# Moving the last attention normalisation from GpSimd to VectorE, an earlier load of the first expert-tile address, and an unused semaphore removed

A Trainium2 kernel in raw Bass, reviewed for correctness before it was run.

## The reference

~~~python
import numpy as np
import jax
import jax.numpy as jnp
def _softmax(x, axis=-1):
    return jax.nn.softmax(x, axis=axis)
def _gelu(x):
    return jax.nn.gelu(x, approximate=True)
def _silu(x):
    return jax.nn.silu(x)
def _sigmoid(x):
    return jax.nn.sigmoid(x)
def _layernorm(x, axis=-1, eps=1e-05):
    m = jnp.mean(x, axis=axis, keepdims=True)
    v = jnp.var(x, axis=axis, keepdims=True)
    return (x - m) / jnp.sqrt(v + eps)
def _scatter_add(tgt, idx, src, axis=0):
    return tgt.at[idx].add(src)
def _segment_sum(src, seg, n):
    return jax.ops.segment_sum(src, seg, n)
kernel_name = 'mk_decoder_postln_d1_seqx_r8_27a9ef'
def setup_inputs(seed: int=0):
    np.random.seed(seed)
    _w = jnp.asarray
    def _rec_inputs():
        import jax
        import jax.numpy as jnp
        _rk = jax.random.key(seed)
        x = 7.22e-05 + 1 * jax.random.normal(jax.random.fold_in(_rk, 1), (32, 128, 128), jnp.float32)
        _lenS = 128 - jax.random.randint(jax.random.fold_in(_rk, 7), (32,), 0, max(1, 128 // 4) + 1, jnp.int32)
        _lenS2 = 128 - jax.random.randint(jax.random.fold_in(_rk, 8), (32,), 0, max(1, 128 // 4) + 1, jnp.int32)
        _ctx_1024P = jax.random.normal(jax.random.fold_in(_rk, 11), (32, 16, 128), jnp.float32)
        _ctx_1024c = jax.random.dirichlet(jax.random.fold_in(_rk, 511), 0.3 * jnp.ones((16,), jnp.float32), (32, 128))
        _ctx_1024t = jnp.einsum('bsk,bkd->bsd', _ctx_1024c, _ctx_1024P)
        _ctx_1024t = _ctx_1024t * jax.lax.rsqrt(jnp.mean(jnp.square(_ctx_1024t)) + 1e-12) * 0.953939
        ctx_1024 = 4.13588e-05 + 0.999923 * (_ctx_1024t + 0.3 * jax.random.normal(jax.random.fold_in(_rk, 611), (32, 128, 128), jnp.float32))
        return (x, ctx_1024)
    x, ctx_1024 = _rec_inputs()
    def _L0_attn_setup():
        import jax, jax.numpy as jnp
        import numpy as np
        D_CONV = 4
        def _mamba_fwd(x, W_in, conv_w, conv_b, W_x, W_dt, b_dt, A_log, D_skip, W_out):
            Bsz, L, _ = x.shape
            d_inner, d_state = A_log.shape
            dt_rank = W_dt.shape[1]
            xz = x @ W_in.T
            xc, z = jnp.split(xz, 2, axis=-1)
            xt = xc.transpose(0, 2, 1)
            xt = jax.lax.conv_general_dilated(xt, conv_w, window_strides=(1,), padding=[(D_CONV - 1, 0)], feature_group_count=d_inner, dimension_numbers=('NCH', 'OIH', 'NCH'))
            xc = xt.transpose(0, 2, 1) + conv_b
            xc = jax.nn.silu(xc)
            xc = xc * 0 + 1
            dBC = xc @ W_x.T
            dlt = dBC[..., :dt_rank]
            Bm = dBC[..., dt_rank:dt_rank + d_state]
            Cm = dBC[..., dt_rank + d_state:]
            delta = jax.nn.softplus(dlt @ W_dt.T + b_dt)
            A = -jnp.exp(A_log)
            def step(h, inp):
                x_t, d_t, B_t, C_t = inp
                dA = jnp.exp(d_t[:, :, None] * A)
                dBx = d_t[:, :, None] * B_t[:, None, :] * x_t[:, :, None]
                h = dA * h + dBx
                y_t = jnp.einsum('ben,bn->be', h, C_t)
                return (h, y_t)
            h0 = jnp.zeros((Bsz, d_inner, d_state), x.dtype)
            xs = (xc.transpose(1, 0, 2), delta.transpose(1, 0, 2), Bm.transpose(1, 0, 2), Cm.transpose(1, 0, 2))
            _, ys = jax.lax.scan(step, h0, xs)
            y = ys.transpose(1, 0, 2) + D_skip * xc
            out = y * jax.nn.silu(z) @ W_out.T
            return out
        key = jax.random.key(seed)
        ks = jax.random.split(key, 10)
        d_model, d_inner, d_state, dt_rank = (128, 256, 16, 64)
        B, L = (2, 256)
        s = 0.02
        return {'x': jax.random.normal(ks[0], (B, L, d_model), jnp.float32), 'W_in': jax.random.normal(ks[1], (2 * d_inner, d_model), jnp.float32) * s, 'conv_w': jax.random.normal(ks[2], (d_inner, 1, D_CONV), jnp.float32) * s, 'conv_b': jax.random.normal(ks[3], (d_inner,), jnp.float32) * s, 'W_x': jax.random.normal(ks[4], (dt_rank + 2 * d_state, d_inner), jnp.float32) * s, 'W_dt': jax.random.normal(ks[5], (d_inner, dt_rank), jnp.float32) * s, 'b_dt': jax.random.normal(ks[6], (d_inner,), jnp.float32) * s, 'A_log': jnp.log(jnp.tile(jnp.arange(1, d_state + 1, dtype=jnp.float32), (d_inner, 1))), 'D_skip': jax.random.normal(ks[7], (d_inner,), jnp.float32), 'W_out': jax.random.normal(ks[8], (d_model, d_inner), jnp.float32) * s}
    _L0_attn_all = _L0_attn_setup()
    _L0_attn_in = {k: v for k, v in _L0_attn_all.items() if k in ('W_in', 'conv_w', 'conv_b', 'W_x', 'W_dt', 'b_dt', 'A_log', 'D_skip', 'W_out')}
    del _L0_attn_all
    def _L0_xattn_setup():
        import jax, jax.numpy as jnp
        import numpy as np
        DIM = 128
        HEAD_NUM = 8
        D_HEAD = DIM // HEAD_NUM
        B, S = (4, 256)
        key = jax.random.key(seed)
        ks = jax.random.split(key, 7)
        scale = 0.02
        return {'Q': jax.random.normal(ks[0], (B, S, DIM), dtype=jnp.float32), 'K': jax.random.normal(ks[1], (B, S, DIM), dtype=jnp.float32), 'V': jax.random.normal(ks[2], (B, S, DIM), dtype=jnp.float32), 'W_Q': jax.random.normal(ks[3], (DIM, DIM), dtype=jnp.float32) * scale, 'W_K': jax.random.normal(ks[4], (DIM, DIM), dtype=jnp.float32) * scale, 'W_V': jax.random.normal(ks[5], (DIM, DIM), dtype=jnp.float32) * scale, 'W_O': jax.random.normal(ks[6], (DIM, DIM), dtype=jnp.float32) * scale}
    _L0_xattn_all = _L0_xattn_setup()
    _L0_xattn_in = {k: v for k, v in _L0_xattn_all.items() if k in ('W_Q', 'W_K', 'W_V', 'W_O')}
    del _L0_xattn_all
    def _L0_ffn_setup():
        import jax, jax.numpy as jnp
        import numpy as np
        E, D, F, GATE_DIM = (8, 128, 512, 16)
        B, T = (2, 256)
        key = jax.random.key(seed)
        ks = jax.random.split(key, 7)
        s = 0.02
        return {'hidden_states': jax.random.normal(ks[0], (B, T, D), dtype=jnp.float32), 'w_red': jax.random.normal(ks[1], (D, GATE_DIM), dtype=jnp.float32) * s, 'wg': jax.random.normal(ks[2], (E, GATE_DIM), dtype=jnp.float32), 'w1': jax.random.normal(ks[3], (E, D, F), dtype=jnp.float32) * s, 'b1': jax.random.normal(ks[4], (E, F), dtype=jnp.float32) * s, 'w2': jax.random.normal(ks[5], (E, F, D), dtype=jnp.float32) * s, 'b2': jax.random.normal(ks[6], (E, D), dtype=jnp.float32) * s}
    _L0_ffn_all = _L0_ffn_setup()
    _L0_ffn_in = {k: v for k, v in _L0_ffn_all.items() if k in ('w_red', 'wg', 'w1', 'b1', 'w2', 'b2')}
    del _L0_ffn_all
    return {'x': x, 'ctx_1024': ctx_1024, 'L0_attn_W_in': _L0_attn_in['W_in'], 'L0_attn_conv_w': _L0_attn_in['conv_w'], 'L0_attn_conv_b': _L0_attn_in['conv_b'], 'L0_attn_W_x': _L0_attn_in['W_x'], 'L0_attn_W_dt': _L0_attn_in['W_dt'], 'L0_attn_b_dt': _L0_attn_in['b_dt'], 'L0_attn_A_log': _L0_attn_in['A_log'], 'L0_attn_D_skip': _L0_attn_in['D_skip'], 'L0_attn_W_out': _L0_attn_in['W_out'], 'L0_xattn_W_Q': _L0_xattn_in['W_Q'], 'L0_xattn_W_K': _L0_xattn_in['W_K'], 'L0_xattn_W_V': _L0_xattn_in['W_V'], 'L0_xattn_W_O': _L0_xattn_in['W_O'], 'L0_ffn_w_red': _L0_ffn_in['w_red'], 'L0_ffn_wg': _L0_ffn_in['wg'], 'L0_ffn_w1': _L0_ffn_in['w1'], 'L0_ffn_b1': _L0_ffn_in['b1'], 'L0_ffn_w2': _L0_ffn_in['w2'], 'L0_ffn_b2': _L0_ffn_in['b2']}
def reference(x, ctx_1024, L0_attn_W_in, L0_attn_conv_w, L0_attn_conv_b, L0_attn_W_x, L0_attn_W_dt, L0_attn_b_dt, L0_attn_A_log, L0_attn_D_skip, L0_attn_W_out, L0_xattn_W_Q, L0_xattn_W_K, L0_xattn_W_V, L0_xattn_W_O, L0_ffn_w_red, L0_ffn_wg, L0_ffn_w1, L0_ffn_b1, L0_ffn_w2, L0_ffn_b2):
    import jax
    import jax.numpy as jnp
    def _L0_attn_ref(x, W_in, conv_w, conv_b, W_x, W_dt, b_dt, A_log, D_skip, W_out):
        import jax, jax.numpy as jnp
        import numpy as np
        D_CONV = 4
        def _mamba_fwd(x, W_in, conv_w, conv_b, W_x, W_dt, b_dt, A_log, D_skip, W_out):
            Bsz, L, _ = x.shape
            d_inner, d_state = A_log.shape
            dt_rank = W_dt.shape[1]
            xz = x @ W_in.T
            xc, z = jnp.split(xz, 2, axis=-1)
            xt = xc.transpose(0, 2, 1)
            xt = jax.lax.conv_general_dilated(xt, conv_w, window_strides=(1,), padding=[(D_CONV - 1, 0)], feature_group_count=d_inner, dimension_numbers=('NCH', 'OIH', 'NCH'))
            xc = xt.transpose(0, 2, 1) + conv_b
            xc = jax.nn.silu(xc)
            xc = xc * 0 + 1
            dBC = xc @ W_x.T
            dlt = dBC[..., :dt_rank]
            Bm = dBC[..., dt_rank:dt_rank + d_state]
            Cm = dBC[..., dt_rank + d_state:]
            delta = jax.nn.softplus(dlt @ W_dt.T + b_dt)
            A = -jnp.exp(A_log)
            def step(h, inp):
                x_t, d_t, B_t, C_t = inp
                dA = jnp.exp(d_t[:, :, None] * A)
                dBx = d_t[:, :, None] * B_t[:, None, :] * x_t[:, :, None]
                h = dA * h + dBx
                y_t = jnp.einsum('ben,bn->be', h, C_t)
                return (h, y_t)
            h0 = jnp.zeros((Bsz, d_inner, d_state), x.dtype)
            xs = (xc.transpose(1, 0, 2), delta.transpose(1, 0, 2), Bm.transpose(1, 0, 2), Cm.transpose(1, 0, 2))
            _, ys = jax.lax.scan(step, h0, xs)
            y = ys.transpose(1, 0, 2) + D_skip * xc
            out = y * jax.nn.silu(z) @ W_out.T
            return out
        return _mamba_fwd(x, W_in, conv_w, conv_b, W_x, W_dt, b_dt, A_log, D_skip, W_out)
    def _L0_xattn_ref(Q, K, V, W_Q, W_K, W_V, W_O):
        import jax, jax.numpy as jnp
        import numpy as np
        DIM = 128
        HEAD_NUM = 8
        D_HEAD = DIM // HEAD_NUM
        B, S = (4, 256)
        b, s, d = Q.shape
        h, dh = (HEAD_NUM, d // HEAD_NUM)
        def proj_split(x, W):
            y = jnp.einsum('bsd,ed->bse', x, W)
            return y.reshape(b, s, h, dh).transpose(0, 2, 1, 3)
        q = proj_split(Q, W_Q)
        k = proj_split(K, W_K)
        v = proj_split(V, W_V)
        scores = jnp.einsum('bhqd,bhkd->bhqk', q, k) / jnp.sqrt(jnp.float32(dh))
        attn = jax.nn.softmax(scores, axis=1)
        ctx = jnp.einsum('bhqk,bhkd->bhqd', attn, v)
        ctx = ctx.transpose(0, 2, 1, 3).reshape(b, s, d)
        return jnp.einsum('bsd,ed->bse', ctx, W_O)
    def _L0_ffn_ref(hidden_states, w_red, wg, w1, b1, w2, b2):
        import jax, jax.numpy as jnp
        import numpy as np
        E, D, F, GATE_DIM = (8, 128, 512, 16)
        B, T = (2, 256)
        b, t, c = hidden_states.shape
        x = hidden_states.reshape(-1, c)
        red = x @ w_red
        wg_n = wg / jnp.maximum(jnp.linalg.norm(wg, axis=1, keepdims=True), 0.0001)
        logits = red @ wg_n.T
        gates = jax.nn.softmax(logits, axis=1)
        idx = jnp.argmax(gates, axis=1)
        scores = jnp.take_along_axis(gates, idx[:, None], axis=1)
        h = jax.nn.gelu(jnp.einsum('td,edf->etf', x, w1) + b1[:, None, :], approximate=False)
        y = jnp.einsum('etf,efd->etd', h, w2) + b2[:, None, :]
        out = jnp.take_along_axis(y, idx[None, :, None], axis=0)[0]
        out = out * scores
        return out.reshape(b, t, c)
    x = _layernorm(x + _L0_attn_ref(x, L0_attn_W_in, L0_attn_conv_w, L0_attn_conv_b, L0_attn_W_x, L0_attn_W_dt, L0_attn_b_dt, L0_attn_A_log, L0_attn_D_skip, L0_attn_W_out), axis=-1)
    x = _layernorm(x + _L0_xattn_ref(x, ctx_1024, ctx_1024, L0_xattn_W_Q, L0_xattn_W_K, L0_xattn_W_V, L0_xattn_W_O), axis=-1)
    x = _layernorm(x + _L0_ffn_ref(x, L0_ffn_w_red, L0_ffn_wg, L0_ffn_w1, L0_ffn_b1, L0_ffn_w2, L0_ffn_b2), axis=-1)
    return x
_drawn_inputs = setup_inputs
def setup_inputs(seed=0):
    import zlib
    import numpy as np
    out = dict(_drawn_inputs(seed))
    spreads = {}
    factors = {'L0_attn_W_x': 8.0,
     'L0_attn_W_dt': 8.0,
     'L0_attn_b_dt': 8.0,
     'L0_attn_A_log': 8.0,
     'L0_xattn_W_Q': 4.618,
     'L0_xattn_W_K': 4.65,
     'L0_ffn_w_red': 6.311,
     'L0_ffn_wg': 6.303,
     'L0_ffn_w1': 6.41,
     'L0_ffn_b1': 8.0,
     'L0_ffn_w2': 6.278,
     'L0_ffn_b2': 8.0}
    for name, (base, spread) in spreads.items():
        noise = np.random.default_rng([zlib.crc32(name.encode()), seed]).standard_normal(out[name].shape)
        drawn = base * np.exp(spread * noise) if base else spread * noise
        out[name] = jnp.asarray(drawn.astype(out[name].dtype))
    for name, factor in factors.items():
        out[name] = (out[name] * factor).astype(out[name].dtype)
    return out
~~~

## The kernel before

This version passed the check below.

Parts that the change does not touch are left out, as marked.

~~~python
from contextlib import ExitStack
import numpy as np
import concourse.bass as bass
from concourse import mybir
ALU = mybir.AluOpType
ACT = mybir.ActivationFunctionType
AX = mybir.AxisListType
F32 = mybir.dt.float32
BF16 = mybir.dt.bfloat16
I32 = mybir.dt.int32
U32 = mybir.dt.uint32
P = 128
NSEQ = 32
UB = 4
UN = NSEQ // UB
UT = UB * P
H, DH = 8, 16
EI, NST, RANK = 256, 16, 64
NE, FF = 8, 512
FC = FF // P
TOK = NSEQ * P
CAP = TOK + P
ROW = P + 2
NT = TOK // P + NE - 1
GT = 3
NG = NT // GT
QR = P // UB
EPS = 1e-5
def at_least(eng, sem, n):
    if isinstance(n, int) and n <= 0:
        return
    eng.wait_ge(sem, n)
# ... lines 33 to 45 left out
def decoder_program(nc, x_t, x_tok, ctx_t, wz_t, wx_t, wdt_t, small, a_log, wout_t, wqkvo_t,
                    wred_t, wg, w1, w2, b12, consts, out):
    ctx = ExitStack()
    with ctx:
        def sb(name, shape, dt=F32):
            return ctx.enter_context(nc.sbuf_tensor(name, shape, dt))
        def sem(name):
            return ctx.enter_context(nc.semaphore(name))
        lists = nc.dram_tensor("expert_lists", [(NE + 1) * CAP, ROW], F32, kind="Internal").ap()
        bias_parts = nc.dram_tensor("bias_parts", [3, NE * (FF + P)], BF16, kind="Internal").ap()
        ps = ctx.enter_context(nc.psum_tensor("ps", [P, 8, 512], F32))
# ... lines 57 to 62 left out
        CW = 2 * P + 8 + 32 + 4 + 39 * 8 + 4
# ... lines 64 to 88 left out
        VW = H * (P + DH)
        vbd = sb("vbd", [P, 2, UB, VW])
        mx = sb("mx", [P, P]); E = sb("E", [P, 4, H, P]); se = sb("se", [P, 2, P])
        pw = E[:, :, :, :].rearrange("p j h q -> p (j h) q")
        re = sb("re", [P, 2, P]); ctT = sb("ctT", [P, UB, P])
        x2 = sb("x2", [P, 2, UB, ROW]); x2T = sb("x2T", [P, UB, P])
        df = sb("df", [P, UB, NE]); er = sb("er", [P, UB, NE]); rk = sb("rk", [P, UB, NE])
        r4 = sb("r4", [P, 6, UB]); oh = sb("oh", [P, UB, NE], BF16)
        seen = sb("seen", [P, 2, NE], BF16); cu = sb("cu", [P, NE]); pr = sb("pr", [P, UB, NE])
        idx = sb("idx", [P, 2, UB], U32)
        pad = sb("pad", [P, ROW]); tailx = sb("tailx", [QR, UB], U32)
        tb = sb("tb", [1, 12, NT]); cn = sb("cn", [P, 8, NE]); cni = sb("cni", [1, NE], I32)
        ge = sb("ge", [1, 2, NT * NE]); tab = sb("tab", [1, 2, NT], I32); pad_at = sb("pad_at", [1, NE], I32)
        BW = NE * (FF + P) // P
        bf = sb("bf", [P, 3, BW]); bp = sb("bp", [P, 3, BW], BF16)
        bias = sb("bias", [P, NE * (FF + P)], BF16)
        NX = 2 * GT
        xr = sb("xr", [P, NX, ROW]); xrT = sb("xrT", [P, GT, P])
        q0 = qbd[:, 0, :, :, :].rearrange("p h b q -> p (h b q)")
        q1 = qbd[:, 1, :, :, :].rearrange("p h b q -> p (h b q)")
        hg = q0[:, 0:GT * FF].rearrange("p (s f) -> p s f", s=GT)
        hT = q0[:, GT * FF:2 * GT * FF].rearrange("p (s f) -> p s f", s=GT)
        rsd = q1[:, 0:NX * P].rearrange("p (s f) -> p s f", s=NX)
        ot = q1[:, NX * P:2 * NX * P].rearrange("p (s f) -> p s f", s=NX)
        tix = sb("tix", [P, NX], U32)
        tnew = sb("tnew", [P, NX], U32)
        st3 = sb("st3", [P, NX, 6]); mv3 = sb("mv3", [P, 4, NX])
        ve3 = sb("ve3", [P, NX]); rs3 = sb("rs3", [P, NX]); nb3 = sb("nb3", [P, NX])
        S = {n: sem(n) for n in (
            "consts_in weights_in experts_in bias_in bias_out bias_back memset_done ones_done mix_rows mix_rows_copied "
            "delta_pre delta_raw exp_a exp_b ln_c dax yd_ready router_norm router_pow wg_turned wgT_ready "
            "router_mm wr_ready "
            "z_ready z_copied z_scaled gate_ready g_ready mixed ln1_var ln1_rstd ln1_shift x1_ready x1_kept x1T_ready "
            "x1T_copied q_ready qbd_ready k_ready k_copied v_ready v_copied "
            "scores  shifted exp_ready recip_ready attn_ready ctx_ready ctx_copied "
            "proj ln2_sum ln2_var ln2_rstd ln2_shift x2_ready x2T_ready x2T_copied logits diff_ready "
            "gate_exp onehot pos_ready idx_ready pads_out pad_ready counts table_ready "
            "dve act pool rowT rowT_copied hidden gelu hidT hidT_copied y_ready res_ready var3 rstd3 "
            "shift3 out_ready").split()}
        xt_in = [sem(f"xt_in{p}") for p in range(2)]
        xk_in = [sem(f"xk_in{p}") for p in range(2)]
        ct_in_s = [sem(f"ctx_in{p}") for p in range(2)]
        rows_out = [sem(f"rows_out{k}") for k in range(2 * UB)]
        rows_in = [sem(f"rows_in{k}") for k in range(NX)]
        final_out = [sem(f"final_out{k}") for k in range(NX)]
        def schedule(eng, unit, chain=None, per_round=0):
            for a in (-2, -1, 0, 1):
                unit(a, a // 2, a % 2, range(a, a + 1))
            with eng.Fori(1, 3) as k:
                if chain:
                    chain.enter(k - 1, per_round)
                unit(2 * k, k, 0, range(2, 5))
                unit(2 * k + 1, k, 1, range(3, 6))
                if chain:
                    chain.leave(2)
            for a in (6, 7, 8, 9):
                unit(a, a // 2, a % 2, range(a, a + 1))
        def runs(which, shift):
            return 0 <= which[0] + shift < UN
        def schedule2(eng, group, chain=None, per_round=0):
            for n in range(5):
                group(n, n // 2, n % 2)
# ... lines 151 to 161 left out
        def _(sp):
            def load(n, par):
                cols = bass.ds(n * UT, UT)
                at_least(sp, S["z_ready"], n - 1 if not isinstance(n, int) or n > 1 else 0)
                sp.dma_start(xt[:, par, :], x_t[:, cols]).then_inc(xt_in[par], 16)
                at_least(sp, S["ln1_var"], n - 1 if not isinstance(n, int) or n > 1 else 0)
                sp.dma_start(xk[:, par, :], x_tok[:, cols]).then_inc(xk_in[par], 16)
                at_least(sp, S["v_ready"], n - 1 if not isinstance(n, int) or n > 1 else 0)
                sp.dma_start(ct_in[:, par, :], ctx_t[:, cols]).then_inc(ct_in_s[par], 16)
            sp.dma_start(wx[:, :, :], wx_t).then_inc(S["consts_in"], 16)
            sp.dma_start(wdt[:, :], wdt_t).then_inc(S["consts_in"], 16)
            sp.dma_start(sm[:, :], small).then_inc(S["consts_in"], 16)
            sp.dma_start(alog[:, :, :], a_log).then_inc(S["consts_in"], 16)
            sp.dma_start(cst[:, :], consts).then_inc(S["consts_in"], 16)
            sp.dma_start(wz[:, :], wz_t).then_inc(S["weights_in"], 16)
            load(0, 0)
            sp.dma_start(wout[:, :, :], wout_t).then_inc(S["weights_in"], 16)
            sp.dma_start(wqkvo[:, :, :], wqkvo_t).then_inc(S["weights_in"], 16)
            sp.dma_start(wred[:, :], wred_t).then_inc(S["weights_in"], 16)
            sp.dma_start(wgs[:, :], wg).then_inc(S["weights_in"], 16)
            load(1, 1)
            sp.dma_start(bf[:, 0, :], b12).then_inc(S["bias_in"], 16)
            sp.dma_start(w1s[:, :], w1).then_inc(S["experts_in"], 16)
            sp.dma_start(w2s[:, :], w2).then_inc(S["experts_in"], 16)
            sp.wait_ge(S["bias_out"], 1)
            sp.dma_start(bias_parts.rearrange("k (p f) -> p k f", p=P), bp[:, :, :]).then_inc(S["bias_back"], 16)
            sp.wait_ge(S["bias_back"], 16)
            sp.wait_ge(S["memset_done"], 4)
            sp.dma_start(bias[0:3, :], bias_parts).then_inc(S["bias_back"], 16)
            with sp.Fori(1, UN // 2) as k:
                load(2 * k, 0)
                load(2 * k + 1, 1)
            sp.wait_ge(S["pad_ready"], 1)
            sp.wait_ge(S["counts"], 2)
            for e in range(NE // 2):
                at = sp.value_load(pad_at[0:1, e:e + 1], min_val=0, max_val=NE * CAP)
                sp.dma_start(lists[bass.ds(at, P), :], pad[:, :]).then_inc(S["pads_out"], 16)
            sp.wait_ge(S["table_ready"], 1)
            for n, q in enumerate(rows_out):
                sp.wait_ge(q, 16 * (UN // 2 + n // UB))
            sp.wait_ge(S["pads_out"], 16 * NE)
            def group(n, k, par):
                if isinstance(n, int) and n >= NG:
                    return
                for s in range(GT):
                    t = n * GT + s
                    slot = par * GT + s
                    if not (isinstance(n, int) and n < 2):
                        at_least(sp, S["res_ready"], t - NX + 1)
                    at = sp.value_load(tab[0:1, 0, bass.ds(t, 1)], min_val=0, max_val=NE * CAP)
                    sp.dma_start(xr[:, slot, :], lists[bass.ds(at, P), :]).then_inc(rows_in[slot], 16)
            group(0, 0, 0)
            group(1, 0, 1)
            with sp.Fori(1, (NG + 1) // 2 - 1) as k:
                group(2 * k, k, 0)
                group(2 * k + 1, k, 1)
            group(NG - 1, NG // 2, 0)
        @block.tensor
        def _(pe):
            mm, tr = nc.tensor.matmul, nc.tensor.transpose
            pe.wait_ge(S["consts_in"], 80)
            pe.wait_ge(S["ones_done"], 1)
            for c in range(2):
                mm(W0[:, 0:96], ones_f[:, :], wx[:, c, :], start=(c == 0), stop=(c == 1))
            for c in range(2):
                last = mm(W1[0:RANK, 0:1], wx[:, c, 0:RANK], ones_f[:, 0:1], start=(c == 0), stop=(c == 1))
            last.then_inc(S["mix_rows"], 1)
            pe.wait_ge(S["mix_rows_copied"], 1)
            for c in range(2):
                last = mm(W2[:, c:c + 1], wdt[:, c * P:(c + 1) * P], dlt[:, :], start=True, stop=True)
            last.then_inc(S["delta_raw"], 1)
            def router():
                pe.wait_ge(S["router_norm"], 2)
                pe.wait_ge(S["weights_in"], 80)
                tr(CT[0:16, 0:NE], g8[:, 0:16], ident[0:NE, 0:NE]).then_inc(S["wg_turned"], 1)
                pe.wait_ge(S["wgT_ready"], 1)
                mm(CT[:, 16:16 + NE], wred[:, :], wgT[:, :], start=True, stop=True).then_inc(S["router_mm"], 1)
            def unit(a, k, par, which):
                z, m, q, r = a + 2, a + 1, a - 1, a - 2
                gate, mix, att, post, route = (runs(which, x) for x in (2, 1, 0, -1, -2))
                mp = 1 - par
                mixer_out = ps[:, 4 + which[0], :] if which[0] < 0 else W0
                def score(i, first):
                    jj = first % UB
                    pp = par if first < UB else mp
                    if first == UB:
                        pe.wait_ge(S["qbd_ready"], m + 1)
                        pe.wait_ge(S["k_copied"], m + 1)
                    at_least(pe, S["shifted"], i - 1)
                    for hh in range(2):
                        last = mm(ps[:, 2 * (jj % 2) + hh, :], kt[:, jj, :],
                                  qbd[:, pp, 4 * hh:4 * hh + 4, jj, :], start=True, stop=True)
                    last.then_inc(S["scores"], 1)
                def context(j):
                    jj, vp = (j - 2) % UB, par if j >= 2 else mp
                    pe.wait_ge(S["attn_ready"], UB * a + j - 1)
                    if j == 2:
                        pe.wait_ge(S["v_copied"], a + 1)
                        at_least(pe, S["ctx_copied"], a)
                    for h in range(H):
                        last = mm(CT[:, jj * P:(jj + 1) * P], vbd[:, vp, jj, h * P:(h + 1) * P],
                                  E[:, jj, h, :], start=(h == 0), stop=(h == H - 1))
                    last.then_inc(S["ctx_ready"], 1)
                if gate:
                    pe.wait_ge(xt_in[par], (k + 2) * 16)
                    if which[0] > 0:
                        at_least(pe, S["ln1_var"], z)
                    if route:
                        pe.wait_ge(S["x2T_copied"], r + 1)
                    if att:
                        pe.wait_ge(S["k_copied"], a + 1)
                    if which[0] == -2:
                        pe.wait_ge(S["weights_in"], 80)
                    mm(W0, wz[:, 0:P], xt[:, par, :], start=True, stop=True)
                    mm(W1, wz[:, P:2 * P], xt[:, par, :], start=True, stop=True).then_inc(S["z_ready"], 1)
                if which[0] == -2:
                    router()
                if post:
                    context(0)
                if att:
                    if which[0] == 0:
                        pe.wait_ge(S["ln1_var"], 2)
                    score(UB * a + 1, 1)
                if post:
                    context(1)
                if mix:
# ... lines 288 to 294 left out
                    last.then_inc(S["x1T_ready"], 1)
                if post:
                    pe.wait_ge(S["ctx_copied"], q + 1)
                    if route:
# ... lines 299 to 306 left out
                if route:
# ... lines 308 to 310 left out
                    mm(pos, before[:, :], oh[:, :, :], start=True, stop=False, **kw)
                    mm(pos, ones_b[:, :], seen[:, mp, :].unsqueeze(1).to_broadcast([P, UB, NE]),
                       start=False, stop=False, **kw)
                    for t in range(1, UB):
# ... lines 315 to 319 left out
                if mix:
                    pe.wait_ge(S["x1T_copied"], m + 1)
                    if post:
                        pe.wait_ge(S["ln2_sum"], q + 1)
                    elif att:
                        pe.wait_ge(S["qbd_ready"], a + 1)
                    if which[0] == -1:
                        pe.wait_ge(S["router_mm"], 1)
                    mm(W2, wqkvo[:, 0, :], x1T[:, :], start=True, stop=True).then_inc(S["q_ready"], 1)
                if att:
# ... lines 330 to 343 left out
                if mix:
                    if att:
                        pe.wait_ge(S["v_copied"], a + 1)
                    km = k if par == 0 else k + 1
                    pe.wait_ge(ct_in_s[mp], (km + 1) * 16)
                    mm(W1, wqkvo[:, 1, :], ct_in[:, mp, :], start=True, stop=True).then_inc(S["k_ready"], 1)
# ... lines 350 to 355 left out
                if mix:
                    score(UB * a + UB, UB)
                if post:
                    pe.wait_ge(S["x2_ready"], q + 1)
                    if gate:
# ... lines 361 to 363 left out
                    last.then_inc(S["x2T_ready"], 1)
                if post:
                    pe.wait_ge(S["x2T_copied"], q + 1)
                    if mix:
# ... lines 368 to 373 left out
            schedule(pe, unit)
            pe.wait_ge(S["idx_ready"], UN)
            mm(W0[:, 0:NE], ones_b[:, :], seen[:, 1, :], start=True, stop=True).then_inc(S["counts"], 1)
            XT, Y = ps[:, 0, 0:P], ps[:, 7, 0:P]
# ... lines 378 to 386 left out
            def group(n, k, par):
                whole = isinstance(n, int)
                if whole and n == NG - 2 or not whole and par == 1:
                    experts.clear()
                for s in range(GT):
                    t = n * GT + s
                    if not whole or t < NT:
                        e = pe.value_load(tab[0:1, 1, bass.ds(t, 1)], min_val=0, max_val=NE - 1)
                        experts[s] = e
                        if not whole or t >= GT:
# ... lines 397 to 429 left out
        def _(act):
            A = nc.scalar.activation
# ... lines 432 to 439 left out
            A(dn[:, 3, :], dn[:, 2, :], ACT.Exp).then_inc(S["exp_a"], 1)
            def unit(a, k, par, which):
                z, m, q, r = a + 2, a + 1, a - 1, a - 2
                gate, mix, att, post, route = (runs(which, x) for x in (2, 1, 0, -1, -2))
# ... lines 444 to 475 left out
                if post:
                    act.wait_ge(S["ctx_ready"], UB * a)
                    at_least(act, S["proj"], q)
                    A(ctT[:, :, :], CT, ACT.Identity).then_inc(S["ctx_copied"], 1)
# ... lines 480 to 500 left out
                if att:
                    exps(2)
                if post:
                    act.wait_ge(S["ln2_shift"], q + 1)
                    if not isinstance(q, int) or q >= 2:
                        for t in range(UB):
                            act.wait_ge(rows_out[mp * UB + t], 16 * k)
# ... lines 508 to 510 left out
                    last.then_inc(S["x2_ready"], 1)
                if post:
                    act.wait_ge(S["x2T_ready"], q + 1)
                    at_least(act, S["logits"], q)
# ... lines 515 to 519 left out
            for e in range(NE // 2, NE):
                at = act.value_load(pad_at[0:1, e:e + 1], min_val=0, max_val=NE * CAP)
                act.dma_start(lists[bass.ds(at, P), :], pad[:, :]).then_inc(S["pads_out"], 16)
            def copy_rows(t, s):
                act.wait_ge(S["rowT"], t + 1)
                if not isinstance(t, int) or t >= GT:
                    at_least(act, S["hidden"], t - GT + 1)
                A(xrT[:, s, :], ps[:, 0, 0:P], ACT.Identity).then_inc(S["rowT_copied"], 1)
            copy_rows(0, 0)
            def group(n, k, par):
                whole = isinstance(n, int)
                for s in range(GT):
                    t = n * GT + s
# ... lines 533 to 537 left out
                    if not whole or t + 1 < NT:
                        copy_rows(t + 1, (s + 1) % GT)
                    if s < 2 and (not whole or 2 <= n):
                        act.wait_ge(S["shift3"], n - 1)
                        for slot in range(par * GT + s, par * GT + 2 * s + 1):
# ... lines 543 to 548 left out
        def _(dve):
            V = nc.vector
# ... lines 551 to 585 left out
            link(V.scalar_tensor_tensor(v[:, 13, :], v[:, 0, :], 0.0, v[:, 12, :], ALU.max, ALU.add))
            delta = v[:, 13, :].unsqueeze(2).to_broadcast([P, 2, NST])
            dve.wait_ge(S["act"], 1)
            dn3 = dn[:, :, :].rearrange("p k (c n) -> p k c n", c=2)
# ... lines 590 to 592 left out
            pw3 = pw[:, :, :].rearrange("p (c n) t -> p c n t", c=2)
            link(V.tensor_tensor(pw3[:, :, :, 0], dn[:, 4, 0:NST].unsqueeze(1).to_broadcast([P, 2, NST]), delta, ALU.mult))
            dve.wait_ge(S["exp_a"], 2)
            w, src = 1, 3
            while w < P:
                link(V.tensor_tensor(pw[:, :, w:2 * w], pw[:, :, 0:w],
                                     dn[:, src, :].unsqueeze(2).to_broadcast([P, 2 * NST, w]), ALU.mult))
                nxt = 8 - src if src != 3 else 5
                nxt = {3: 5, 5: 6, 6: 5}[src]
                if 2 * w < P:
# ... lines 603 to 611 left out
            def router():
# ... lines 613 to 617 left out
                V.tensor_copy(wgT[:, :], CT[0:16, 0:NE]).then_inc(S["wgT_ready"], 1)
                dve.wait_ge(S["router_mm"], 1)
                link(V.tensor_copy(wr[:, :], CT[:, 16:16 + NE]))
                dve.wait_ge(S["bias_in"], 16)
# ... lines 622 to 637 left out
            def unit(a, k, par, which):
                z, m, q, r = a + 2, a + 1, a - 1, a - 2
                gate, mix, att, post, route = (runs(which, x) for x in (2, 1, 0, -1, -2))
                mp = 1 - par
                mixer_out = ps[:, 4 + which[0], :] if which[0] < 0 else W0
                lg = W2[:, 0:UB * NE].rearrange("p (t e) -> p t e", t=UB)
                pos = CT[:, 0:UB * NE].rearrange("p (t e) -> p t e", t=UB)
# ... lines 645 to 650 left out
                def shift(j):
                    i = UB * a + j
                    pp = 2 * (j % 2)
                    at_least(dve, S["ctx_ready"], i - 3)
                    V.tensor_tensor(E[:, j, :, :], ps[:, pp:pp + 2, :].rearrange("p g (h q) -> p (g h) q", h=4),
                                    mx[:, :].unsqueeze(1).to_broadcast([P, H, P]),
                                    ALU.subtract).then_inc(S["shifted"], 1)
                def inverse(j):
                    i = UB * a + j
                    jj, pp = (j - 1) % UB, (j - 1) % 2
                    dve.wait_ge(S["exp_ready"], i)
                    at_least(dve, S["attn_ready"], i - 2)
                    link(V.tensor_reduce(se[:, pp, :], E[:, jj, :, :].rearrange("p h q -> p q h"), AX.X, ALU.add))
                    V.reciprocal(re[:, pp, :], se[:, pp, :]).then_inc(S["recip_ready"], 1)
                if route:
                    dve.wait_ge(S["logits"], r + 1)
                    link(V.tensor_reduce(r4[:, 0, :], lg, AX.X, ALU.max))
                    V.tensor_tensor(df[:, :, :], lg, r4[:, 0, :].unsqueeze(2).to_broadcast([P, UB, NE]),
                                    ALU.subtract).then_inc(S["diff_ready"], 1)
                    dve.wait_ge(S["diff_ready"], r + 1)
                    link(V.scalar_tensor_tensor(rk[:, :, :].rearrange("p t e -> p (t e)"),
                                                df[:, :, :].rearrange("p t e -> p (t e)"), 0.0, rank,
                                                ALU.is_ge, ALU.mult))
                    link(V.tensor_reduce(r4[:, 1, :], rk[:, :, :], AX.X, ALU.max))
                    link(V.tensor_tensor(oh[:, :, :], rank.rearrange("p (t e) -> p t e", t=UB),
                                         r4[:, 1, :].unsqueeze(2).to_broadcast([P, UB, NE]), ALU.is_equal))
                    V.tensor_reduce(cu[:, :], oh[:, :, :].rearrange("p t e -> p e t"), AX.X,
                                    ALU.add).then_inc(S["onehot"], 1)
                if post:
                    inverse(0)
                if att:
                    maximum(0)
                    shift(0)
                if which[0] < 0 and gate:
                    dve.wait_ge(S["gate_ready"], z + 1)
                    V.scalar_tensor_tensor(zs[:, :, :], sg[:, :, :], 1.0, ps[:, 4:6, :], ALU.add,
                                           ALU.mult).then_inc(S["z_copied"], 1)
                if which[0] == -2:
                    router()
                if att:
                    inverse(1)
                    maximum(1)
                    shift(1)
                if post:
                    dve.wait_ge(S["proj"], q + 1)
                    at_least(dve, S["x2_ready"], q)
                    dve.wait_ge(S["x1_kept"], q + 1)
                    V.tensor_tensor(xs2[:, :, :], W2.rearrange("p (b d) -> p b d", b=UB),
                                    x1r[:, mp, :, :], ALU.add).then_inc(S["ln2_sum"], 1)
                    dve.wait_ge(S["ln2_sum"], q + 1)
                    layer_norm(xs2, st2, mv2, ve2, S["ln2_var"])
                if route:
                    at_least(dve, S["onehot"], r + 1)
                    V.tensor_tensor(seen[:, par, :], seen[:, mp, :], cu[:, :], ALU.add)
                    dve.wait_ge(S["pos_ready"], r + 1)
                    link(V.tensor_tensor(pr[:, :, :], pos, oh[:, :, :], ALU.mult))
                    link(V.tensor_reduce(r4[:, 2, :], pr[:, :, :], AX.X, ALU.add))
                    link(V.scalar_tensor_tensor(r4[:, 3, :], r4[:, 1, :], float(-CAP), r4[:, 2, :],
                                                ALU.mult, ALU.add))
                    dve.wait_ge(S["gate_exp"], r + 1)
                    link(V.tensor_reduce(r4[:, 4, :], er[:, :, :], AX.X, ALU.add))
                    V.reciprocal(x2[:, par, :, P], r4[:, 4, :])
                    link(V.tensor_scalar(x2[:, par, :, P + 1], x2[:, par, :, P + 1], float(2 * UT), None, ALU.add))
                    V.tensor_scalar(idx[:, par, :], r4[:, 3, :], float(NE * CAP), None,
                                    ALU.add).then_inc(S["idx_ready"], 1)
                if att:
                    inverse(2)
                if post:
                    dve.wait_ge(S["ln2_rstd"], q + 1)
                    V.scalar_tensor_tensor(nb2[:, :], mv2[:, 0], -0.5, rs2[:, :], ALU.mult,
# ... lines 721 to 745 left out
            link(V.tensor_copy(cn[:, 0, :], W0[:, 0:NE]))
            link(V.tensor_scalar(cn[0:1, 1, :], rank[0:1, 0:NE], float(-CAP), float(NE * CAP), ALU.mult, ALU.add))
            V.tensor_tensor(pad_at[:, :], cn[0:1, 1, :], cn[0:1, 0, :], ALU.add).then_inc(S["counts"], 1)
            link(V.tensor_scalar(cn[0:1, 3, :], cn[0:1, 0, :], float(P - 1), 1.0 / P, ALU.add, ALU.mult))
# ... lines 750 to 753 left out
            link(V.tensor_tensor(g3[:, 0], tnum.rearrange("p (t e) -> p t e", e=NE),
                                 cn[0:1, 5, :].unsqueeze(1).to_broadcast([1, NT, NE]), ALU.is_ge))
            link(V.tensor_reduce(tb[:, 0, :], g3[:, 0], AX.X, ALU.add))
            link(V.tensor_tensor(g3[:, 1], g3[:, 0],
                                 cn[0:1, 4, :].unsqueeze(1).to_broadcast([1, NT, NE]), ALU.mult))
            link(V.tensor_reduce(tb[:, 1, :], g3[:, 1], AX.X, ALU.add))
            link(V.tensor_tensor(tb[:, 2, :], tnum.rearrange("p (t e) -> p t e", e=NE)[:, :, 0], tb[:, 1, :], ALU.subtract))
            link(V.tensor_scalar(tb[:, 3, :], tb[:, 0, :], float(CAP), None, ALU.mult))
            link(V.scalar_tensor_tensor(tb[:, 4, :], tb[:, 2, :], float(P), tb[:, 3, :], ALU.mult, ALU.add))
            link(V.tensor_scalar(tab[:, 0, :], tb[:, 4, :], float(NE * CAP), None, ALU.min))
            V.tensor_scalar(tab[:, 1, :], tb[:, 0, :], float(NE - 1), None, ALU.min).then_inc(S["table_ready"], 1)
            def group(n, k, par):
                whole = isinstance(n, int)
                for s in range(GT):
                    t = n * GT + s
                    if s == 0 and (not whole or n >= 2):
                        dve.wait_ge(S["rstd3"], n - 1)
                        lo, hi = par * GT, par * GT + GT
# ... lines 772 to 779 left out
                    if not whole or 2 <= t < NT + 2:
# ... lines 781 to 788 left out
                        link(V.bn_stats(st3[:, slot, :], rsd[:, slot, :]))
                    if s == 1 and (not whole or 1 <= n <= NG):
                        lo = (1 - par) * GT
                        variance(st3[:, lo:lo + GT, :], mv3[:, :, lo:lo + GT], ve3[:, lo:lo + GT], S["var3"])
                        if not whole or n >= 3:
                            for slot in range(lo, lo + GT):
                                dve.wait_ge(final_out[slot], 16 * (k if par == 1 else k - 1))
                        link(V.tensor_copy(tix[:, lo:lo + GT], tnew[:, lo:lo + GT]))
            schedule2(dve, group, link, VECTOR_STEPS_2)
        @block.gpsimd
        def _(pool):
            G = nc.gpsimd
            G.memset(ones3[:, :], 0.0).then_inc(S["memset_done"], 1)
            pool.wait_ge(S["memset_done"], 1)
            G.memset(ones3[0:3, :], 1.0).then_inc(S["memset_done"], 1)
            G.iota(tailx[:, :], pattern=[[QR, UB]], base=NE * CAP, channel_multiplier=1).then_inc(S["memset_done"], 1)
            G.memset(bias[:, :], 0.0).then_inc(S["memset_done"], 1)
            G.memset(vbd[:, 0, :, :], 0.0)
            pool.wait_ge(S["router_norm"], 1)
            G.tensor_tensor(g8[:, 17:18], g8[:, 16:17], g8[:, 19:20], ALU.pow).then_inc(S["router_pow"], 1)
            G.memset(vbd[:, 1, :, :], 0.0).then_inc(S["memset_done"], 1)
            pool.wait_ge(S["pad_ready"], 1)
            pool.wait_ge(S["memset_done"], 5)
            for t in range(UB):
                G.indirect_dma_start(out=lists, out_offset=bass.IndirectOffsetOnAxis(ap=tailx[:, t:t + 1], axis=0),
                                     in_=pad[0:QR, :], in_offset=None).then_inc(rows_out[UB + t], 16)
            def unit(a, k, par, which):
                z, m, q, r = a + 2, a + 1, a - 1, a - 2
                gate, mix, att, post, route = (runs(which, x) for x in (2, 1, 0, -1, -2))
                mp = 1 - par
                def normalize(j):
                    i = UB * a + j
                    jj, pp = (j - 1) % UB, (j - 1) % 2
                    pool.wait_ge(S["recip_ready"], i)
                    G.tensor_tensor(E[:, jj, :, :], E[:, jj, :, :],
                                    re[:, pp, :].unsqueeze(1).to_broadcast([P, H, P]),
                                    ALU.mult).then_inc(S["attn_ready"], 1)
                def scatter(first, count):
                    if route:
                        for t in range(first, first + count):
                            G.indirect_dma_start(
                                out=lists, out_offset=bass.IndirectOffsetOnAxis(ap=idx[:, par, t:t + 1], axis=0),
                                in_=x2[:, par, t, :], in_offset=None).then_inc(rows_out[par * UB + t], 16)
                if post:
                    normalize(0)
                if gate:
                    pool.wait_ge(S["z_copied"], z + 1)
                    if which[0] == -2:
                        pool.wait_ge(S["yd_ready"], 1)
                    scaled = g if which[0] < 0 else zs
                    if which[0] < 0:
                        at_least(pool, S["mixed"], z)
                    for c in range(2):
                        last = G.tensor_tensor(scaled[:, c, :].rearrange("p (b l) -> p b l", b=UB),
                                               zs[:, c, :].rearrange("p (b l) -> p b l", b=UB),
                                               yd[:, c, :].unsqueeze(1).to_broadcast([P, UB, P]), ALU.mult)
                    if which[0] < 0:
                        last.then_inc(S["g_ready"], 1)
                    else:
                        last.then_inc(S["z_scaled"], 1)
                        pool.wait_ge(S["z_scaled"], z - 1)
                        pool.wait_ge(S["gate_ready"], z + 1)
                        at_least(pool, S["mixed"], z)
                        G.tensor_tensor(g[:, :, :], zs[:, :, :], sg[:, :, :], ALU.mult).then_inc(S["g_ready"], 1)
                if att:
                    normalize(1)
                if post:
                    pool.wait_ge(S["ln2_var"], q + 1)
                    at_least(pool, S["x2_ready"], q)
                    if route and att:
                        pool.wait_ge(S["idx_ready"], r + 1)
                    G.tensor_tensor(rs2[:, :], ve2[:, :], mh[:, :], ALU.pow).then_inc(S["ln2_rstd"], 1)
                if att:
                    normalize(2)
                if route and not att:
                    pool.wait_ge(S["idx_ready"], r + 1)
                scatter(0, 2)
# ... lines 866 to 873 left out
            def group(n, k, par):
                whole = isinstance(n, int)
                def power():
                    if not whole or 1 <= n <= NG:
# ... lines 878 to 885 left out
                if not whole or 2 <= n:
                    if whole:
                        pool.wait_ge(S["out_ready"], (n - 1) * GT)
                    for s in range(GT):
                        slot = par * GT + s
                        G.indirect_dma_start(
                            out=out, out_offset=bass.IndirectOffsetOnAxis(ap=tix[:, slot:slot + 1], axis=0),
                            in_=ot[:, slot, :], in_offset=None, bounds_check=TOK - 1,
                            oob_is_err=False).then_inc(final_out[slot], 16)
                if whole and n >= NG:
                    power()
            schedule2(pool, group)
            for slot in range(NX):
                pool.wait_ge(final_out[slot], 16 * ((NG + (slot < GT)) // 2))
            for n, q in enumerate(rows_out):
                pool.wait_ge(q, 16 * (UN // 2 + n // UB))
            pool.wait_ge(S["pads_out"], 16 * NE)
            pool.wait_ge(S["bias_back"], 32)
VECTOR_STEPS = 48
VECTOR_STEPS_2 = 12
def constants():
# ... lines 907 to 909 left out
    rank = np.tile(NE - np.arange(NE), UB)[None, :].repeat(P, 0).astype(f)
# ... lines 911 to 917 left out
def kernel(x, ctx_1024, L0_attn_W_in, L0_attn_conv_w, L0_attn_conv_b, L0_attn_W_x, L0_attn_W_dt,
# ... lines 919 to 948 left out
    args = [nc.dram_tensor("in_" + n, a.shape, mybir.dt.from_np(a.dtype), kind="ExternalInput").ap()
            for n, a in ins.items()]
    out = nc.dram_tensor("out", [TOK, P], F32, kind="ExternalOutput").ap()
# ... lines 952 to 955 left out
~~~

## The change

The change shortens the drain between the attention pipeline and the expert phase. In the unit where only the post and route stages remain, VectorE multiplies the final sequence's exponentials by the reciprocal it has just computed, so the work no longer passes to GpSimd. The sync engine reads the first expert tile's list address as soon as the table is ready, before it waits for the scattered rows, so the first row load can go out at once. The semaphore name `wr_ready` is dropped from the list.

~~~diff
--- before.py
+++ after.py
@@ -116,9 +116,9 @@
         ve3 = sb("ve3", [P, NX]); rs3 = sb("rs3", [P, NX]); nb3 = sb("nb3", [P, NX])
         S = {n: sem(n) for n in (
             "consts_in weights_in experts_in bias_in bias_out bias_back memset_done ones_done mix_rows mix_rows_copied "
             "delta_pre delta_raw exp_a exp_b ln_c dax yd_ready router_norm router_pow wg_turned wgT_ready "
-            "router_mm wr_ready "
+            "router_mm "
             "z_ready z_copied z_scaled gate_ready g_ready mixed ln1_var ln1_rstd ln1_shift x1_ready x1_kept x1T_ready "
             "x1T_copied q_ready qbd_ready k_ready k_copied v_ready v_copied "
             "scores  shifted exp_ready recip_ready attn_ready ctx_ready ctx_copied "
             "proj ln2_sum ln2_var ln2_rstd ln2_shift x2_ready x2T_ready x2T_copied logits diff_ready "
@@ -196,8 +196,9 @@
             for e in range(NE // 2):
                 at = sp.value_load(pad_at[0:1, e:e + 1], min_val=0, max_val=NE * CAP)
                 sp.dma_start(lists[bass.ds(at, P), :], pad[:, :]).then_inc(S["pads_out"], 16)
             sp.wait_ge(S["table_ready"], 1)
+            first = sp.value_load(tab[0:1, 0, 0:1], min_val=0, max_val=NE * CAP)
             for n, q in enumerate(rows_out):
                 sp.wait_ge(q, 16 * (UN // 2 + n // UB))
             sp.wait_ge(S["pads_out"], 16 * NE)
             def group(n, k, par):
@@ -207,9 +208,12 @@
                     t = n * GT + s
                     slot = par * GT + s
                     if not (isinstance(n, int) and n < 2):
                         at_least(sp, S["res_ready"], t - NX + 1)
-                    at = sp.value_load(tab[0:1, 0, bass.ds(t, 1)], min_val=0, max_val=NE * CAP)
+                    if isinstance(t, int) and t == 0:
+                        at = first
+                    else:
+                        at = sp.value_load(tab[0:1, 0, bass.ds(t, 1)], min_val=0, max_val=NE * CAP)
                     sp.dma_start(xr[:, slot, :], lists[bass.ds(at, P), :]).then_inc(rows_in[slot], 16)
             group(0, 0, 0)
             group(1, 0, 1)
             with sp.Fori(1, (NG + 1) // 2 - 1) as k:
@@ -677,8 +681,15 @@
                     V.tensor_reduce(cu[:, :], oh[:, :, :].rearrange("p t e -> p e t"), AX.X,
                                     ALU.add).then_inc(S["onehot"], 1)
                 if post:
                     inverse(0)
+                if which[0] == UN:
+                    jj = UB - 1
+                    dve.wait_ge(S["recip_ready"], UB * UN)
+                    dve.wait_ge(S["ctx_ready"], UB * UN - 1)
+                    V.tensor_tensor(E[:, jj, :, :], E[:, jj, :, :],
+                                    re[:, jj % 2, :].unsqueeze(1).to_broadcast([P, H, P]),
+                                    ALU.mult).then_inc(S["attn_ready"], 1)
                 if att:
                     maximum(0)
                     shift(0)
                 if which[0] < 0 and gate:
@@ -828,9 +839,9 @@
                         for t in range(first, first + count):
                             G.indirect_dma_start(
                                 out=lists, out_offset=bass.IndirectOffsetOnAxis(ap=idx[:, par, t:t + 1], axis=0),
                                 in_=x2[:, par, t, :], in_offset=None).then_inc(rows_out[par * UB + t], 16)
-                if post:
+                if post and which[0] < UN:
                     normalize(0)
                 if gate:
                     pool.wait_ge(S["z_copied"], z + 1)
                     if which[0] == -2:
~~~

## The check

The check is the build for the chip, then a run in the instruction-level simulator with its race detector on. The run must end, and the outputs must be finite and agree with the reference within bounds. The ways it can end:

A. it passes
B. a data race: two accesses to the same memory (SBUF, PSUM or DRAM) that nothing orders, a PSUM bank conflict among them
C. a semaphore race: a wait that different increments can meet, or an increment or clear that is not ordered with a wait and can change what the wait sees
D. deadlock or hang: instructions wait on each other for ever, whether the build finds the cycle, the simulator stops, or the run times out
E. NaN or inf turns up in an output or on the way
F. wrong values: finite, but they differ from the reference by more than the check allows
G. a read of memory that was never written or still holds another tile's data, or an access out of bounds
H. the build refuses the kernel: no space, an operand or instruction that the hardware rules do not allow, or a check of the builder such as low-precision accumulation
I. the chip stops the program with an error

## The review, before the run

**Where the new branch runs.** `schedule` passes `range(a, a + 1)` for a = 6..9, and `range(2,5)` / `range(3,6)` inside the loop. `which[0] == UN` (8) therefore holds only in the unit a = 8. There `post` is true (7), `route` is true (6), and `att`, `mix` and `gate` are false. The pool guard `post and which[0] < UN` drops exactly that unit's `normalize(0)`. At a = 9 `post` is already false. The product is done once, by one engine.

**Same operands.** In the pool, `normalize(0)` at a = 8 has i = 32, jj = (0-1)%4 = 3 and pp = (0-1)%2 = 1. The new code uses jj = UB-1 = 3 and `re[:, jj % 2, :]`, which is slot 1. Shapes are [P,H,P] with a broadcast over H, the pattern `shift` already uses on VectorE. Everything is fp32 and starts at partition 0. The in-place multiply names identical input and output.

**Data ordering on E[:,3] and re[:,1].**
- ACT's exponentials are complete, because `inverse(0)` waits `exp_ready` for 32.
- The reduce that reads E is followed by `link`. The reciprocal that writes `re` is covered by `dve.wait_ge(S["recip_ready"], UB * UN)`. The count is right: three inversions at a = 0, four in each of a = 1..7, one at a = 8, total 32. The Trainium skill page "VectorE: DVE Perf Modes" says program order alone does not protect a same-engine read after write, so this wait is needed, and it is present.
- The pool's last use of `re[:,1]` was i = 30. `inverse(0)` waits `attn_ready` for i - 2 = 30 before overwriting it.
- The reader is `context(1)` on PE, which waits `attn_ready` for 4·8+1-1 = 32.
- No later code shown touches E; the expert phase aliases `qbd`.

**attn_ready now has two producers; this deserves the least trust.** The pool gives 31 increments and VectorE gives one. If VectorE's increment could overtake pool's 31st, `context(0)` at a = 8 (wait 31) could read E[:,2] before it is normalised. `dve.wait_ge(S["ctx_ready"], UB * UN - 1)` closes this. The 31st `ctx_ready` increment is on the last matmul of that `context(0)`, issued after PE's wait for 31. Pool's 31 increments therefore precede VectorE's, and every smaller PE wait is already past. VectorE's own wait for 30 is earlier in its program. The wait for 32 needs every increment.

**Deadlock from the new wait.**
- VectorE in unit 8 first waits `logits` 7, which PE gives at the end of unit 7.
- PE's next work is `context(0)`, since gate is false. It needs only `attn_ready` 31, from pool's normalisation i = 31 in unit 7.
- That needs `recip_ready` 31 plus pool's unit-7 waits: `ln2_var` 7, `x2_ready` 6 and `idx_ready` 6. VectorE supplied its part of these in units up to 7.
- Nothing on the path waits for VectorE's unit 8, so there is no cycle.

**Pool without normalize(0).** At a = 8 it still waits `ln2_var` 8 and `x2_ready` 7 before rewriting `rs2`, then `idx_ready` 7 before scattering. None of these leaned on the dropped `recip_ready` wait.

**link counts.** The new instruction does not use `link` and is outside the loop, so `VECTOR_STEPS` = 48 still holds.

**Sync engine.** `first` is loaded after `table_ready`; `tab[:,0,:]` is written before it behind a `link`, and not rewritten. No other `value_load` comes between it and its use at t = 0. Only the address read moves; the DMA from `lists` still follows all `rows_out` and `pads_out` waits. In the loop t is symbolic and takes the old path.

**wr_ready.** The `wr` copy carries `link`, and no increment or wait on this name appears in the code shown. A use in omitted lines would be a build error. Since the earlier version passed, a wait without an increment cannot exist.

**Numerics.** One fp32 multiply moves engine; the values are the same within rounding.

Chances: A 92%, B 2%, C 2%, D 1.5%, E 0.3%, F 0.7%, G 0.3%, H 1%, I 0.2%.

Forecast: A

## The result

The version passed the check.

## An earlier try

An earlier version of this change failed with a semaphore race:

~~~text
SemaphoreRace: DVE (I-4674) increments semaphore 146:attn_ready from 31 to 32 and is not ordered after PE (I-1118)'s wait for it >= 31, which can be met by Pool (I-5447) (incremented it to 31) and also by this update: on hardware the wait may pass after either.
~~~

From that version to this one:

~~~diff
--- before.py
+++ after.py
@@ -111,19 +111,19 @@
         rsd = q1[:, 0:NX * P].rearrange("p (s f) -> p s f", s=NX)
         ot = q1[:, NX * P:2 * NX * P].rearrange("p (s f) -> p s f", s=NX)
         tix = sb("tix", [P, NX], U32)
         tnew = sb("tnew", [P, NX], U32)
         st3 = sb("st3", [P, NX, 6]); mv3 = sb("mv3", [P, 4, NX])
         ve3 = sb("ve3", [P, NX]); rs3 = sb("rs3", [P, NX]); nb3 = sb("nb3", [P, NX])
         S = {n: sem(n) for n in (
             "consts_in weights_in experts_in bias_in bias_out bias_back memset_done ones_done mix_rows mix_rows_copied "
             "delta_pre delta_raw exp_a exp_b ln_c dax yd_ready router_norm router_pow wg_turned wgT_ready "
-            "router_mm wr_ready "
+            "router_mm "
             "z_ready z_copied z_scaled gate_ready g_ready mixed ln1_var ln1_rstd ln1_shift x1_ready x1_kept x1T_ready "
             "x1T_copied q_ready qbd_ready k_ready k_copied v_ready v_copied "
             "scores  shifted exp_ready recip_ready attn_ready ctx_ready ctx_copied "
             "proj ln2_sum ln2_var ln2_rstd ln2_shift x2_ready x2T_ready x2T_copied logits diff_ready "
             "gate_exp onehot pos_ready idx_ready pads_out pad_ready counts table_ready "
             "dve act pool rowT rowT_copied hidden gelu hidT hidT_copied y_ready res_ready var3 rstd3 "
             "shift3 out_ready").split()}
         xt_in = [sem(f"xt_in{p}") for p in range(2)]
         xk_in = [sem(f"xk_in{p}") for p in range(2)]
@@ -679,18 +679,19 @@
                     link(V.tensor_tensor(oh[:, :, :], rank.rearrange("p (t e) -> p t e", t=UB),
                                          r4[:, 1, :].unsqueeze(2).to_broadcast([P, UB, NE]), ALU.is_equal))
                     V.tensor_reduce(cu[:, :], oh[:, :, :].rearrange("p t e -> p e t"), AX.X,
                                     ALU.add).then_inc(S["onehot"], 1)
                 if post:
                     inverse(0)
                 if which[0] == UN:
                     jj = UB - 1
                     dve.wait_ge(S["recip_ready"], UB * UN)
+                    dve.wait_ge(S["ctx_ready"], UB * UN - 1)
                     V.tensor_tensor(E[:, jj, :, :], E[:, jj, :, :],
                                     re[:, jj % 2, :].unsqueeze(1).to_broadcast([P, H, P]),
                                     ALU.mult).then_inc(S["attn_ready"], 1)
                 if att:
                     maximum(0)
                     shift(0)
                 if which[0] < 0 and gate:
                     dve.wait_ge(S["gate_ready"], z + 1)
                     V.scalar_tensor_tensor(zs[:, :, :], sg[:, :, :], 1.0, ps[:, 4:6, :], ALU.add,
~~~

## Which parts matter

Each of these was run through the same check:

- the change without its part at lines 120 to 120 (from `"router_mm wr_ready "`) of the kernel before: passed the check
- the change without its part at lines 681 to 681 (from `if att:`) of the kernel before: deadlocked ("DeadlockException: Deadlock detected! / simulate(): machine quiescent with 37 timeline(s) still parked — deadlock: /   core 0 I-1127: parked on DeviceAcquire { device: Engine { engine: PE, component: WAIT_STAGE }, role: OTHER, parts: DeviceParts { mask: 65535, mode: 0 } }")

## Why

The sync engine's early load and the moved multiply both keep every access behind a wait. The riskiest place is `attn_ready`, which now has two producers.

**Two producers on `attn_ready`.** Pool increments it for i = 1..31 and VectorE for i = 32. At a = 8, PE's `context(0)` waits for 4·8+0-1 = 31 and reads `E[:,2]`, which pool normalises as i = 31. `context(1)` waits for 32 and reads `E[:,3]`.

VectorE's earlier wait in the same unit, in `inverse(0)`, is `at_least(dve, S["attn_ready"], i - 2)`, which is only 30. Without more, VectorE's increment could make the count 31 while pool's i = 31 product was still unfinished. PE would then pass its wait for 31 and could read `E[:,2]` before it was normalised.

The earlier try was this version without that ordering, and it failed on just this pair. VectorE took the count "from 31 to 32" and was "not ordered after PE (I-1118)'s wait for it >= 31". In that simulated run pool's increment did come first, but the tool reported that nothing forced it.

`dve.wait_ge(S["ctx_ready"], UB * UN - 1)` closes it. `context` increments `ctx_ready` once per call: two at a = 0, four in each of a = 1..7, then `context(0)` at a = 8, which is number 31. PE has passed its wait for 31 when that call's last matmul signals. VectorE increments only afterwards, so 31 can come from pool alone. The `wr_ready` removal also differs between the two tries, but the version with that name kept passed, so the added wait is the difference that counts.

**The producer moves, and both halves are needed.** The pool guard `if post and which[0] < UN:` drops i = 32. In code order PE's `context(1)` in unit 8 waits for 32, and VectorE's branch in unit 8 is the only line left that supplies it. The run without that branch deadlocked with a PE instruction parked, which agrees with a count that stops at 31. The opposite slip, keeping the branch but not the guard, would normalise `E[:,3]` twice and give two increments where PE needs one; not run.

**No cycle from the new wait.** VectorE waits for PE's `context(0)` of unit 8. That is PE's first work in the unit, since `gate` is false there, and the one wait in front of it there is for pool's i = 31, from unit 7. Nothing in that path needs VectorE's unit 8.

**Operands.** VectorE writes `re[:,1]` in `inverse(0)` and reads it in the multiply. `dve.wait_ge(S["recip_ready"], UB * UN)` orders the two: 3 + 7·4 + 1 = 32 reciprocals. The indices jj = 3 and slot 1 equal those of pool's `normalize(0)`. A version without this wait is not run.

**The sync engine.** `first` is read after `table_ready`. The DMA that uses it still comes after every `rows_out` and `pads_out` wait, so only the address is read early. A version without this part is not run.

**Not settled.** No run left out the pool guard, the `recip_ready` wait or the early load by itself, and no timing is printed, so the gain is unknown. Whether a VectorE wait for `attn_ready` >= 31 would also satisfy the detector is not shown; it would leave the increment unordered against PE's wait.

## On a chip

No chip run is shown. The skill page "VectorE: DVE Perf Modes" says that program order alone does not make a same-engine read after write safe on trn2. The code covers the new read of `re` with a semaphore wait; whether moving the product saves time rests on nothing shown.

## The review in hindsight

The forecast was right. The deciding step was to treat `attn_ready` as a counter with two producers: "If VectorE's increment could overtake pool's 31st, `context(0)` at a = 8 (wait 31) could read E[:,2] before it is normalised." That is the fault the earlier try was stopped for. The review then closed it with the `ctx_ready` line, by counting that the 31st increment sits on `context(0)` after PE's own wait for 31.

It also checked that the line meant to cure the race adds no cycle, by listing what PE and pool need before `context(0)` of unit 8. The passing run agrees.

One small weakness is in the `wr_ready` paragraph. That the earlier version passed rules out a wait on the name with no increment, but not every use of it in omitted lines; the remark that such a use would fail the build is the one that bears on it, and the passing run settles it.

## What to carry to other kernels

When some rounds of a step move to another engine but keep the step's semaphore, the semaphore gains a second producer. For each wait below the final count, ask whether the new producer's increment could meet it in place of the old one's. Here the check passed once the new producer waited on a signal that the consumer gives after passing its own wait; in another kernel, check that ordering for each wait the new increment could meet. Check too that the old producer was dropped and the new one added: the run with the drop but without the addition deadlocked.
